# A change to a kernel

A Trainium2 kernel in raw Bass. Each change is traced through the code before it is run; then its result is given, and at the end why.

## The inputs

From the reference program:

~~~python
kernel_name = 'mk_prb_d1_jaxref_r8_664e59'
_drawn_inputs = setup_inputs
def setup_inputs(seed: int=0):
    np.random.seed(seed)
    _w = jnp.asarray
    def _L0_attn_setup():
        import jax, jax.numpy as jnp
        import numpy as np
        ALPHA = 0.99
        EMBED_DIM = 128
        SEQ_LEN = 256
        BATCH = 4
        key = jax.random.key(seed)
        k1, k2, k3 = jax.random.split(key, 3)
        x = jax.random.normal(k1, (BATCH, SEQ_LEN, EMBED_DIM), dtype=jnp.float32)
        scale = 1.0 / np.sqrt(EMBED_DIM)
        W_qkv = jax.random.uniform(k2, (3 * EMBED_DIM, EMBED_DIM), dtype=jnp.float32, minval=-scale, maxval=scale)
        b_qkv = jax.random.uniform(k3, (3 * EMBED_DIM,), dtype=jnp.float32, minval=-scale, maxval=scale)
        return {'x': x, 'W_qkv': W_qkv, 'b_qkv': b_qkv}
    _L0_attn_in = _L0_attn_setup()
    def _L0_ffn_setup():
        import jax, jax.numpy as jnp
        import numpy as np
        B, K, D = (128, 32, 128)
        E = 32
        H = int(D * 0.25)
        def _rsqrt_uniform(key, shape, d):
            bound = d ** (-0.5)
            return jax.random.uniform(key, shape, jnp.float32, -bound, bound)
        key = jax.random.key(seed)
        ks = jax.random.split(key, 7)
        return {'x': jax.random.normal(ks[0], (B, K, D), jnp.float32), 'router_w': _rsqrt_uniform(ks[1], (E, D), D), 'router_b': _rsqrt_uniform(ks[2], (E,), D), 'weights1': _rsqrt_uniform(ks[3], (E, D, H), H), 'bias1': _rsqrt_uniform(ks[4], (E, H), H), 'weights2': _rsqrt_uniform(ks[5], (E, H, D), D), 'bias2': _rsqrt_uniform(ks[6], (E, D), D)}
    _L0_ffn_in = _L0_ffn_setup()
    _d = {'L0_attn_x': _L0_attn_in['x'], 'L0_attn_W_qkv': _L0_attn_in['W_qkv'], 'L0_attn_b_qkv': _L0_attn_in['b_qkv'], 'L0_ffn_router_w': _L0_ffn_in['router_w'], 'L0_ffn_router_b': _L0_ffn_in['router_b'], 'L0_ffn_weights1': _L0_ffn_in['weights1'], 'L0_ffn_bias1': _L0_ffn_in['bias1'], 'L0_ffn_weights2': _L0_ffn_in['weights2'], 'L0_ffn_bias2': _L0_ffn_in['bias2']}
    _x0 = _d['L0_attn_x']
    _d['L0_attn_x'] = jax.random.normal(jax.random.fold_in(jax.random.key(seed), 1), (8, 256, 128), dtype=_x0.dtype)
    del _x0
    return _d
def setup_inputs(seed=0):
    import zlib
    import numpy as np
    out = dict(_drawn_inputs(seed))
    spreads = {}
    factors = {'L0_ffn_bias1': 8.0, 'L0_ffn_bias2': 3.534}
    for name, (base, spread) in spreads.items():
        noise = np.random.default_rng([zlib.crc32(name.encode()), seed]).standard_normal(out[name].shape)
        drawn = base * np.exp(spread * noise) if base else spread * noise
        out[name] = jnp.asarray(drawn.astype(out[name].dtype))
    for name, factor in factors.items():
        out[name] = (out[name] * factor).astype(out[name].dtype)
    return out
~~~

## The kernel

This version passes the check below. Parts that the changes do not touch are left out, as marked.

~~~python
from contextlib import ExitStack
import numpy as np
import concourse.bass as bass
from concourse import mybir
F32 = mybir.dt.float32
F32R = mybir.dt.float32r
BF16 = mybir.dt.bfloat16
ALU = mybir.AluOpType
ACT = mybir.ActivationFunctionType
AX = mybir.AxisListType
P = 128
D = 128
SEQ = 256
BATCH = 8
TOK = BATCH * SEQ
GT = 512
NG = TOK // GT
NT = GT // P
NS = GT // SEQ
E = 32
H = 32
EB = P // H
NB = E // EB
VW = D + E + 1
ALPHA = 0.99
EPS = 1e-5
WARM = 9
QUAD = 4
RP = QUAD
RH = NB
Q = QUAD
BR = 2 * E
HT = NT // 2
W1_ENDS = (QUAD, QUAD + 2, NB)
W2_ENDS = (QUAD, NB)
OFF = float(2.0 ** 120)
LOWEST = float(np.finfo(np.float32).min)
A_ID = 0
A_Q = A_ID + P
A_BQ = A_Q + D
A_BK = A_BQ + 1
A_K = A_BK + 1
A_ROW = A_K + D
A_W = A_ROW + VW
L_ROW = 0
L_DESC = L_ROW + VW
L_GATE = L_DESC + E
L_B2 = L_GATE + E // QUAD
L_B1 = L_B2 + D
L_UNIT = L_B1 + H
L_W = L_UNIT + NB
S_G = 0
S_W = S_G + D
S_U = S_W + 1
S_C = S_U + 1 + D
def decay_mask():
    j, i = np.arange(P)[:, None], np.arange(SEQ)[None, :]
    decay = np.float32(ALPHA) ** np.maximum(i - j, 0).astype(np.float32)
    return np.where(i >= j, decay / np.float32(np.sqrt(D)), 0).astype(np.float32)
def expert_gates():
    row, col = np.arange(P)[:, None], np.arange(E // QUAD)[None, :]
    own = (col // EB * QUAD + row // E) * EB + col % EB
    return np.where(row % E == own, OFF, -OFF).astype(np.float32)
def wait(eng, sem, value):
    if value > 0:
        eng.wait_ge(sem, value)
def build(nc, x_d, xT_d, early_d, late_d, w1_d, w2_d, mask_d, out_d):
    with ExitStack() as ctx:
        def sb(name, shape, dt=F32):
            return ctx.enter_context(nc.sbuf_tensor(name, shape, dt))
        def ps(name, shape=(P, GT), dt=F32):
            return ctx.enter_context(nc.psum_tensor(name, list(shape), dt))
        def sem(name):
            return ctx.enter_context(nc.semaphore(name))
        early = sb("early", [P, A_W])
        late = sb("late", [P, L_W])
# ... lines 77 to 80 left out
        w1_lo = sb("w1_lo", [P, E * H], F32R)
        w2 = sb("w2", [P, NB * D])
        w2_hi = sb("w2_hi", [P, NB * D], F32R)
        w2_lo = sb("w2_lo", [P, NB * D], F32R)
        row_w = early[:, A_ROW:A_W]
        row_b = late[:, L_ROW:L_DESC]
        g_hi = sb("g_hi", [P, D], F32R)
        g_lo = sb("g_lo", [P, D], F32R)
        u_col = sb("u_col", [P, 1])
        bqk = sb("bqk", [P, 1])
        ones = sb("ones", [P, P])
        minus_half = sb("minus_half", [P, NT])
        warm = sb("warm", [P, 1])
        b2_parts = sb("b2_parts", [P, D], F32R)
        b1_hi = sb("b1_hi", [P, H], F32R)
        gate = sb("gate", [P, NB // QUAD, EB, H], F32R)
        unit_hi = sb("unit_hi", [P, NB], F32R)
        unit_rest = sb("unit_rest", [P, NB])
        rest_out = sb("rest_out", [P, 1])
        rest_back = sb("rest_back", [P, 1])
        x = sb("x", [P, TOK])
        xT_hi = sb("xT_hi", [P, TOK], F32R)
        xT_lo = sb("xT_lo", [P, TOK], F32R)
        route = sb("route", [P, TOK], F32R)
# ... lines 105 to 131 left out
        hid_lo = sb("hid_lo", [P, RH, GT], F32R)
        ps_hid = [ps(f"ps_hid{i}") for i in range(RP)]
        ps_y = ps("ps_y")
        ps_t = ps("ps_t")
        ps_a = ps("ps_a")
        ps_b = ps("ps_b")
        x0_in, xrest_in, xT_in = [sem(name) for name in ("x0_in", "xrest_in", "xT_in")]
        early_in, late_in, mask_in = [sem(name) for name in ("early_in", "late_in", "mask_in")]
        w1_in, w2_in = [sem(name) for name in ("w1_in", "w2_in")]
        out_stored = sem("out_stored")
        ones_ready, half_set, bqk_ready, setup_mm, rowb_ready = [
            sem(name) for name in ("ones_ready", "half_set", "bqk_ready", "setup_mm", "rowb_ready")]
        warm_done = sem("warm_done")
        g_hi_ready, g_lo_ready, roww_ready, u_ready, ident_ready = [
            sem(name) for name in ("g_hi_ready", "g_lo_ready", "roww_ready", "u_ready", "ident_ready")]
        w1_hi_ready, w1_lo_ready, w2_hi_ready, w2_lo_ready = [
            sem(name) for name in ("w1_hi_ready", "w1_lo_ready", "w2_hi_ready", "w2_lo_ready")]
        b2_hi_ready, b2_ready, b1_ready, gate_ready, unit_ready, rest_mm, rest_ready = [
            sem(name) for name in ("b2_hi_ready", "b2_ready", "b1_ready", "gate_ready", "unit_ready",
                                   "rest_mm", "rest_ready")]
        stats_step, eps_ready, rstd_ready, xn_ready = [
            sem(name) for name in ("stats_step", "eps_ready", "rstd_ready", "xn_ready")]
        xT_mm, xT_ready, xT_late_ready, xT_hi_ready, xT_lo_ready = [
            sem(name) for name in ("xT_mm", "xT_ready", "xT_late_ready", "xT_hi_ready", "xT_lo_ready")]
        rows_mm, lean_ready, v_ready, v_hi_ready, v_lo_ready = [
            sem(name) for name in ("rows_mm", "lean_ready", "v_ready", "v_hi_ready", "v_lo_ready")]
        key_mm, key_ready, key_hi_ready, key_lo_ready = [
            sem(name) for name in ("key_mm", "key_ready", "key_hi_ready", "key_lo_ready")]
        argmax_step, onehot_ready, route_mm, route_ready = [
            sem(name) for name in ("argmax_step", "onehot_ready", "route_mm", "route_ready")]
        sc_mm, sc_ready, sc_hi_ready, sc_lo_ready = [
            sem(name) for name in ("sc_mm", "sc_ready", "sc_hi_ready", "sc_lo_ready")]
        att_mm, att_ready, out_ready, half_mm, half_ready = [
            sem(name) for name in ("att_mm", "att_ready", "out_ready", "half_mm", "half_ready")]
        hid_mm, hid_hi_ready, hid_lo_ready, hid_used = [
            sem(name) for name in ("hid_mm", "hid_hi_ready", "hid_lo_ready", "hid_used")]
        last = NG - 1
        def cols(t, n):
            return t[:, bass.ts(n, GT)]
        def half(t, h):
            return t[:, last * GT + h * GT // 2:last * GT + (h + 1) * GT // 2]
        def last_y(h):
            return (ps_y, ps_a)[h][:, 0:GT // 2]
        def first(h):
            return slice(h * GT // 2, (h + 1) * GT // 2)
        xk_first = [ps_t[:, 0:GT // 2], ps_y[:, 0:GT // 2]]
        set_up, set_up_late = ps_hid[QUAD - 1], ps_hid[QUAD - 2]
        def hid_bank(k):
            return ps_hid[k % RP][:]
        def route_bank(n):
            return ps_y if n == 0 else ps_t
        def piece_of(ends, piece):
            return slice((0, *ends)[piece] * P, ends[piece] * P)
        def pieces_for(ends, b):
            return 1 + sum(b >= end for end in ends)
        block = ctx.enter_context(nc.Block())
        @block.sync
        def _(sp):
            sp.dma_start(x[:, 0:GT], x_d[:, 0:GT]).then_inc(x0_in, 16)
            sp.wait_ge(x0_in, 16)
            sp.dma_start(w1[:], w1_d).then_inc(w1_in, 16)
            sp.dma_start(late[:], late_d).then_inc(late_in, 16)
            sp.dma_start(w2[:], w2_d).then_inc(w2_in, 16)
            sp.dma_start(mask[:], mask_d).then_inc(mask_in, 16)
            sp.dma_start(x[:, GT:], x_d[:, GT:]).then_inc(xrest_in, 16)
            sp.dma_start(x_byT[:], xT_d).then_inc(xT_in, 16)
            for n in range(last):
                sp.wait_ge(out_ready, n + 1)
                sp.dma_start(cols(out_d, n), cols(outT, n)).then_inc(out_stored, 16)
            for h in range(2):
                sp.wait_ge(half_ready, h + 1)
                sp.dma_start(half(out_d, h), half(outT, h)).then_inc(out_stored, 16)
            sp.wait_ge(out_stored, 16 * (NG + 1))
        @block.gpsimd
        def _(pool):
            pool.memset(ones[:], 1.0).then_inc(ones_ready, 1)
            pool.memset(minus_half[:], -0.5).then_inc(half_set, 1)
            def norm_scale(n):
                wait(pool, eps_ready, n + 2)
                pool.tensor_tensor(rstd[:], var_eps[:], minus_half[:], ALU.pow).then_inc(rstd_ready, 1)
            def norm_scale_first(h):
                tiles = slice(h * HT, (h + 1) * HT)
                wait(pool, eps_ready, h + 1)
                pool.tensor_tensor(rstd[:, tiles], var_eps[:, tiles], minus_half[:, tiles],
                                   ALU.pow).then_inc(rstd_ready, 1)
            def split_values(n):
                wait(pool, v_hi_ready, n + 1)
                wait(pool, att_mm, n - 1)
                pool.tensor_tensor(v_lo[n % 2][:], v[n % 2][:, 0:NT:2, :], v_hi[n % 2][:].bitcast(F32),
                                   ALU.subtract).then_inc(v_lo_ready, 1)
            def split_keys(n):
                wait(pool, key_hi_ready, n + 1)
                wait(pool, sc_mm, n)
                pool.tensor_tensor(keyT_lo[:], keyT[:, 0:NT:2, :], keyT_hi[:].bitcast(F32),
                                   ALU.subtract).then_inc(key_lo_ready, 1)
            def split_scores(n):
                wait(pool, sc_hi_ready, n + 1)
                wait(pool, att_mm, n)
                pool.tensor_tensor(sc0_lo[:], sc0[:], sc0_hi[:].bitcast(F32),
                                   ALU.subtract).then_inc(sc_lo_ready, 1)
            def split_w1(piece):
                w = piece_of(W1_ENDS, piece)
                wait(pool, w1_hi_ready, min(piece, 1) + 1)
                pool.tensor_tensor(w1_lo[:, w], w1[:, w], w1_hi[:, w].bitcast(F32),
                                   ALU.subtract).then_inc(w1_lo_ready, 1)
            def split_w2(piece):
                w = piece_of(W2_ENDS, piece)
                wait(pool, w2_hi_ready, piece + 1)
                pool.tensor_tensor(w2_lo[:, w], w2[:, w], w2_hi[:, w].bitcast(F32),
                                   ALU.subtract).then_inc(w2_lo_ready, 1)
# ... lines 242 to 244 left out
            split_w1(0)
            pool.wait_ge(gate_ready, 1)
            split_keys(0)
            split_w1(1)
            split_w1(2)
            norm_scale(1)
            pool.wait_ge(xn_ready, 2 * NT)
            split_w2(0)
            split_values(0)
# ... lines 254 to 266 left out
        def _(act):
            def hidden_hi(g, b):
                k = g * NB + b
                wait(act, hid_mm, k + 1)
                wait(act, hid_used, k + 1 - RH)
                act.activation(hid_hi[:, b, :], hid_bank(k), ACT.Relu).then_inc(hid_hi_ready, 1)
            def evacuate_x(n):
                wait(act, xT_mm, n + 2)
                act.activation(xT[n % 2][:], ps_t[:], ACT.Copy).then_inc(xT_ready, 1)
                act.activation(cols(xT_hi, n), ps_t[:], ACT.Copy).then_inc(xT_hi_ready, 1)
            def value_hi(n):
                wait(act, v_ready, 2 * n + 2)
                wait(act, att_mm, n - 1)
                act.activation(v_hi[n % 2][:], v[n % 2][:, 0:NT:2, :], ACT.Copy).then_inc(v_hi_ready, 1)
            def evacuate_keys(n):
                wait(act, key_mm, n + 1)
                wait(act, sc_mm, n)
                wait(act, key_lo_ready, n)
                act.activation(keyT[:], ps_t[:], ACT.Identity, bias=u_col[:]).then_inc(key_ready, 1)
                act.activation(keyT_hi[:], ps_t[:].rearrange("p (t k) -> p t k", t=NT)[:, 0:NT:2, :],
                               ACT.Identity, bias=u_col[:]).then_inc(key_hi_ready, 1)
            def evacuate_route(n):
                wait(act, route_mm, n + 1)
                act.activation(cols(route, n), route_bank(n)[:], ACT.Copy).then_inc(route_ready, 1)
            def scores_hi(n):
                wait(act, sc_ready, n + 1)
                wait(act, att_mm, n)
                act.activation(sc0_hi[:], sc0[:], ACT.Copy).then_inc(sc_hi_ready, 1)
            act.wait_ge(ones_ready, 1)
            act.activation(warm[:], ones[:, 0:1], ACT.Relu).then_inc(warm_done, 1)
            act.wait_ge(warm_done, 1)
            act.dma_start(early[:], early_d).then_inc(early_in, 16)
            act.wait_ge(setup_mm, 1)
            act.activation(row_w[:, D + E:VW], set_up[:, S_W:S_U], ACT.Copy).then_inc(roww_ready, 1)
            act.activation(u_col[:], set_up[:, S_U:S_U + 1], ACT.Copy).then_inc(u_ready, 1)
            act.activation(g_hi[:], set_up[:, 0:D], ACT.Copy).then_inc(g_hi_ready, 1)
            act.wait_ge(xT_mm, 1)
            act.activation(xT[0][:, 0:HT, :], xk_first[0], ACT.Copy).then_inc(xT_ready, 1)
            act.activation(xT_hi[:, first(0)], xk_first[0], ACT.Copy).then_inc(xT_hi_ready, 1)
            act.wait_ge(w1_in, 16)
            w1_early, w1_rest = slice(0, W1_ENDS[0] * P), slice(W1_ENDS[0] * P, E * H)
            act.activation(w1_hi[:, w1_early], w1[:, w1_early], ACT.Copy).then_inc(w1_hi_ready, 1)
            act.wait_ge(xT_late_ready, 1)
            act.activation(xT_hi[:, first(1)], xk_first[1], ACT.Copy).then_inc(xT_hi_ready, 1)
            act.wait_ge(setup_mm, 2)
            act.wait_ge(late_in, 16)
            act.activation(row_b[:, D + E:VW], set_up_late[:, 0:1], ACT.Copy).then_inc(rowb_ready, 1)
            act.activation(b1_hi[:], late[:, L_B1:L_UNIT], ACT.Copy).then_inc(b1_ready, 1)
            act.activation(unit_hi[:], late[:, L_UNIT:L_W], ACT.Copy).then_inc(b1_ready, 1)
            act.activation(b2_parts[:], late[:, L_B2:L_B1], ACT.Copy).then_inc(b2_hi_ready, 1)
            act.activation(w1_hi[:, w1_rest], w1[:, w1_rest], ACT.Copy).then_inc(w1_hi_ready, 1)
            act.wait_ge(u_ready, 1)
            evacuate_keys(0)
            evacuate_route(0)
            act.wait_ge(w2_in, 16)
            w2_early, w2_late = slice(0, W2_ENDS[0] * D), slice(W2_ENDS[0] * D, NB * D)
            act.activation(w2_hi[:, w2_early], w2[:, w2_early], ACT.Copy).then_inc(w2_hi_ready, 1)
            for g in range(NG):
                n = g + 1
                for b in range(QUAD):
                    hidden_hi(g, b)
                if g == 0:
                    act.activation(w2_hi[:, w2_late], w2[:, w2_late], ACT.Copy).then_inc(w2_hi_ready, 1)
                    value_hi(0)
                    act.wait_ge(rest_mm, 1)
                    act.activation(rest_out[:], ps_t[:, 0:1], ACT.Copy).then_inc(rest_ready, 1)
                    act.activation(rest_back[:], ps_t[:, 0:1], ACT.Copy, scale=-1.0).then_inc(rest_ready, 1)
                    scores_hi(0)
                if g < last:
                    evacuate_x(n)
                if g > 0:
                    scores_hi(g)
                for b in range(QUAD, NB):
                    hidden_hi(g, b)
                if g < last:
                    evacuate_route(n)
                    value_hi(n)
                    evacuate_keys(n)
        @block.vector
        def _(dve):
            def hidden_lo(g, b):
                k = g * NB + b
                wait(dve, hid_hi_ready, k + 1)
                dve.scalar_tensor_tensor(hid_lo[:, b, :], hid_bank(k), unit_rest[:, b:b + 1],
                                         hid_hi[:, b, :].bitcast(F32), ALU.max, ALU.subtract).then_inc(hid_lo_ready, 1)
            def norm_sums(n):
                for t in range(NT):
                    part = dve.bn_stats(stats[:, t, :], x[:, n * GT + t * P:n * GT + (t + 1) * P])
                part.then_inc(stats_step, 1)
            def norm_moments(n):
                wait(dve, stats_step, 2 * n + 3)
                for t in range(NT):
                    part = dve.bn_aggr(mv[:, t, :], stats[:, t, :])
                part.then_inc(stats_step, 1)
                wait(dve, stats_step, 2 * n + 4)
                wait(dve, rstd_ready, n + 1)
                dve.tensor_scalar(var_eps[:], mv[:, :, 1], EPS, None, ALU.add).then_inc(eps_ready, 1)
            def norm_stats_first(h):
                tiles = range(h * HT, (h + 1) * HT)
                for t in tiles:
                    part = dve.bn_stats(stats[:, t, :], x[:, t * P:(t + 1) * P])
                part.then_inc(stats_step, 1)
                wait(dve, stats_step, 2 * h + 1)
                for t in tiles:
                    part = dve.bn_aggr(mv[:, t, :], stats[:, t, :])
                part.then_inc(stats_step, 1)
                wait(dve, stats_step, 2 * h + 2)
                dve.tensor_scalar(var_eps[:, tiles.start:tiles.stop], mv[:, tiles.start:tiles.stop, 1], EPS, None,
                                  ALU.add).then_inc(eps_ready, 1)
            def norm_apply(n, tiles=range(NT)):
                wait(dve, rstd_ready, n + 2 if tiles.start == 0 and n > 0 else tiles.stop // HT)
                wait(dve, xT_mm, n + 1 if n > 0 else 0)
                for t in tiles:
                    dve.tensor_scalar(xn[:, t, :], x[:, n * GT + t * P:n * GT + (t + 1) * P],
                                      mv[:, t, 0:1], rstd[:, t:t + 1], ALU.subtract,
                                      ALU.mult).then_inc(xn_ready, 1)
            def split_x(n):
                wait(dve, xT_hi_ready, n + 2)
                dve.tensor_tensor(cols(xT_lo, n), ps_t[:], cols(xT_hi, n).bitcast(F32),
                                  ALU.subtract).then_inc(xT_lo_ready, 1)
            def evacuate_leanings(n):
                wait(dve, rows_mm, 2 * n + 2)
                for k, bank in enumerate((ps_a, ps_b)):
                    dve.tensor_tensor(lean[:, 2 * k:2 * k + 2],
                                      bank[:].rearrange("p (t c) -> p t c", t=2)[:, :, D + E],
                                      row_b[:, D + E:].broadcast_to([P, 2]), ALU.add).then_inc(lean_ready, 1)
            def build_gate():
                shape = [P, E // QUAD, H]
                dve.tensor_tensor(gate[:].rearrange("p q e h -> p (q e) h"),
                                  b1_hi[:].bitcast(F32).unsqueeze(1).broadcast_to(shape),
                                  late[:, L_GATE:L_B2].unsqueeze(2).broadcast_to(shape),
                                  ALU.min).then_inc(gate_ready, 1)
            def evacuate_values(n):
                wait(dve, rows_mm, 2 * n + 2)
                wait(dve, att_mm, n - 1)
                wait(dve, v_lo_ready, n - 1)
                for k, bank in enumerate((ps_a, ps_b)):
                    dve.tensor_tensor(v[n % 2][:, 2 * k:2 * k + 2, :],
                                      bank[:].rearrange("p (t c) -> p t c", t=2)[:, :, 0:D],
                                      row_b[:, 0:D].unsqueeze(1).broadcast_to([P, 2, D]),
                                      ALU.add).then_inc(v_ready, 1)
            def top_logits(n, k):
                wait(dve, rows_mm, 2 * n + k + 1)
                for t in (2 * k, 2 * k + 1):
                    bank = (ps_a, ps_b)[k]
                    c = (t % 2) * SEQ + D
                    part = dve.tensor_tensor_reduce(logits[:, t, :], bank[:, c:c + E], row_b[:, D:D + E], 1.0,
                                                    LOWEST, ALU.add, ALU.max, top[:, t:t + 1])
                if k == 1:
                    part.then_inc(argmax_step, 1)
            def rank_top(n):
                wait(dve, argmax_step, 4 * n + 1)
                dve.tensor_tensor(is_top[:], logits[:], top[:].unsqueeze(2).broadcast_to([P, NT, E]),
                                  ALU.is_equal).then_inc(argmax_step, 1)
                wait(dve, argmax_step, 4 * n + 2)
                dve.tensor_tensor(rank[:], is_top[:],
                                  late[:, L_DESC:L_GATE].unsqueeze(1).broadcast_to([P, NT, E]),
                                  ALU.mult).then_inc(argmax_step, 1)
                wait(dve, argmax_step, 4 * n + 3)
                dve.tensor_reduce(top_rank[:], rank[:], AX.X, ALU.max).then_inc(argmax_step, 1)
                wait(dve, argmax_step, 4 * n + 4)
                wait(dve, route_mm, n)
                dve.tensor_tensor(onehot[:], rank[:].unsqueeze(2).broadcast_to([P, NT, Q, E]),
                                  top_rank[:].unsqueeze(2).unsqueeze(3).broadcast_to([P, NT, Q, E]),
                                  ALU.is_equal).then_inc(onehot_ready, 1)
            def mask_scores(n):
                wait(dve, sc_mm, n + 1)
                wait(dve, lean_ready, 2 * n + 2)
                wait(dve, att_mm, n)
                wait(dve, sc_lo_ready, n)
# ... lines 437 to 440 left out
                for s in range(NS):
                    part = dve.scalar_tensor_tensor(sc1[:, s, :], ps_b[:, s * P:(s + 1) * P],
                                                    lean[:, 2 * s + 1:2 * s + 2], mask[:, 0:P],
                                                    ALU.add, ALU.mult)
                part.then_inc(sc_ready, 1)
            def add_attention(n):
                wait(dve, att_mm, n + 1)
                wait(dve, rest_ready, 2)
                dve.scalar_tensor_tensor(cols(attT, n), ps_t[:], rest_back[:], cols(x_byT, n), ALU.add,
                                         ALU.add).then_inc(att_ready, 1)
            def combine(g):
                wait(dve, att_ready, g + 1)
                wait(dve, hid_used, NB * (g + 1))
                dve.scalar_tensor_tensor(cols(outT, g), ps_y[:], rest_out[:], cols(attT, g), ALU.max,
                                         ALU.add).then_inc(out_ready, 1)
            def combine_half(h):
                if h == 0:
                    wait(dve, att_ready, NG)
                wait(dve, half_mm, h + 1)
                dve.scalar_tensor_tensor(half(outT, h), last_y(h), rest_out[:], half(attT, h), ALU.max,
                                         ALU.add).then_inc(half_ready, 1)
            def split_x_first(h):
                wait(dve, xT_hi_ready, h + 1)
                dve.tensor_tensor(xT_lo[:, first(h)], xk_first[h], xT_hi[:, first(h)].bitcast(F32),
                                  ALU.subtract).then_inc(xT_lo_ready, 1)
            dve.wait_ge(x0_in, 16)
            norm_stats_first(0)
# ... lines 468 to 479 left out
            top_logits(0, 0)
            split_x_first(1)
            top_logits(0, 1)
            rank_top(0)
            dve.wait_ge(b1_ready, 2)
            build_gate()
            dve.tensor_tensor(unit_rest[:], unit_hi[:].bitcast(F32), late[:, L_UNIT:L_W],
                              ALU.subtract).then_inc(unit_ready, 1)
            dve.wait_ge(b2_hi_ready, 1)
            low = slice(E, BR)
            dve.tensor_tensor(b2_parts[low, :], late[low, L_B2:L_B1], b2_parts[low, :].bitcast(F32),
                              ALU.subtract).then_inc(b2_ready, 1)
            dve.wait_ge(rowb_ready, 1)
            evacuate_leanings(0)
            evacuate_values(0)
# ... lines 495 to 505 left out
            for g in range(NG):
# ... lines 507 to 529 left out
                if g < last:
                    evacuate_leanings(n)
                    evacuate_values(n)
                if n < last:
                    norm_apply(n + 1)
            combine_half(0)
            combine_half(1)
        @block.tensor
        def _(pe):
            ident = early[:, A_ID:A_Q]
            pieces = [slice(h * GT // 2, (h + 1) * GT // 2) for h in range(2)]
            def hidden(g, b):
                k = g * NB + b
                w = slice(b * P, (b + 1) * P)
                acc = hid_bank(k)
                wait(pe, hid_lo_ready, k + 1 - RP)
                wait(pe, xT_lo_ready, g + 2)
                if g == 0:
                    wait(pe, w1_lo_ready, pieces_for(W1_ENDS, b))
                pe.matmul(acc, w1_hi[:, w], cols(xT_hi, g), start=True, stop=False)
                pe.matmul(acc, w1_hi[:, w], cols(xT_lo, g), start=False, stop=False)
                pe.matmul(acc, w1_lo[:, w], cols(xT_hi, g), start=False, stop=False)
            def lead_hidden():
                lead = [(ps_hid[b][:], slice(b * P, (b + 1) * P)) for b in range(QUAD)]
                wait(pe, w1_hi_ready, 1)
                wait(pe, xT_hi_ready, 2)
                wait(pe, rowb_ready, 1)
                wait(pe, g_lo_ready, 1)
                wait(pe, u_ready, 1)
                for acc, w in lead:
                    pe.matmul(acc, w1_hi[:, w], cols(xT_hi, 0), start=True, stop=False)
                key_products(0)
                for acc, w in lead:
                    pe.matmul(acc, w1_hi[:, w], cols(xT_lo, 0), start=False, stop=False)
                pe.wait_ge(ident_ready, 1)
                spread_route(0)
                wait(pe, w1_lo_ready, 1)
                for acc, w in lead:
                    pe.matmul(acc, w1_lo[:, w], cols(xT_hi, 0), start=False, stop=False)
            def quad_gates(g, q):
                wait(pe, route_ready, g + 1)
                wait(pe, gate_ready, 1)
                for i in range(QUAD):
                    rows = slice(i * E, (i + 1) * E)
                    pe.matmul(hid_bank(g * NB + q * QUAD + i), gate[rows, q].rearrange("p e h -> p (e h)"),
                              cols(route, g)[rows], start=False, stop=True).then_inc(hid_mm, 1)
            def rest_product():
                wait(pe, unit_ready, 1)
                wait(pe, w2_in, 16)
                wait(pe, key_hi_ready, 1)
                for b in range(NB):
                    part = pe.matmul(ps_t[:, 0:1], w2[:, b * D:(b + 1) * D], unit_rest[:, b:b + 1],
                                     start=b == 0, stop=b == NB - 1)
                part.then_inc(rest_mm, 1)
            def output(g, b):
                k = g * NB + b
                w = slice(b * D, (b + 1) * D)
                if b == 0:
                    wait(pe, out_ready, g)
                    wait(pe, route_ready, g + 1)
                    wait(pe, b2_ready, 1)
                    pe.matmul(ps_y[:], b2_parts[:], cols(route, g), start=True, stop=False)
                wait(pe, hid_hi_ready, k + 1)
                if g == 0:
                    wait(pe, w2_lo_ready, pieces_for(W2_ENDS, b))
                pe.matmul(ps_y[:], w2_hi[:, w], hid_hi[:, b, :], start=False, stop=False)
                pe.matmul(ps_y[:], w2_lo[:, w], hid_hi[:, b, :], start=False, stop=False)
                wait(pe, hid_lo_ready, k + 1)
                pe.matmul(ps_y[:], w2_hi[:, w], hid_lo[:, b, :], start=False,
                          stop=b == NB - 1).then_inc(hid_used, 1)
            def last_output(b):
                k = last * NB + b
                w = slice(b * D, (b + 1) * D)
                if b == 0:
                    wait(pe, out_ready, last)
                    wait(pe, sc_ready, NG)
                    for h in range(2):
                        pe.matmul(last_y(h), b2_parts[:], half(route, h), start=True, stop=False)
                wait(pe, hid_hi_ready, k + 1)
                if b < NB - 1:
                    for h, piece in enumerate(pieces):
                        pe.matmul(last_y(h), w2_hi[:, w], hid_hi[:, b, piece], start=False, stop=False)
                    for h, piece in enumerate(pieces):
                        pe.matmul(last_y(h), w2_lo[:, w], hid_hi[:, b, piece], start=False, stop=False)
                wait(pe, hid_lo_ready, k + 1)
                for h, piece in enumerate(pieces):
                    if b == NB - 1:
                        pe.matmul(last_y(h), w2_hi[:, w], hid_hi[:, b, piece], start=False, stop=False)
                        pe.matmul(last_y(h), w2_lo[:, w], hid_hi[:, b, piece], start=False, stop=False)
                    product = pe.matmul(last_y(h), w2_hi[:, w], hid_lo[:, b, piece], start=False,
                                        stop=b == NB - 1)
                    if b == NB - 1:
                        product.then_inc(half_mm, 1)
            def transpose_x(n):
                wait(pe, key_hi_ready, n)
                wait(pe, rest_ready, 2)
                for t in range(NT):
                    wait(pe, xn_ready, NT * n + t + 1)
                    part = pe.transpose(ps_t[:, t * P:(t + 1) * P], xn[:, t, :], ident)
                part.then_inc(xT_mm, 1)
            def transpose_first(h):
                for t in range(HT):
                    wait(pe, xn_ready, h * HT + t + 1)
                    part = pe.transpose(xk_first[h][:, t * P:(t + 1) * P], xn[:, h * HT + t, :], ident)
                part.then_inc(xT_mm, 1)
            def row_products(n):
                wait(pe, xT_ready, n + 1)
                wait(pe, sc_ready, n)
                for t in range(NT):
                    if n == 0 and t == HT:
                        wait(pe, xT_late_ready, 1)
                    bank = (ps_a, ps_b)[t // 2]
                    part = pe.matmul(bank[:, (t % 2) * SEQ:(t % 2) * SEQ + VW], xT[n % 2][:, t, :], row_w,
                                     start=True, stop=True)
                    if t % 2 == 1:
                        part.then_inc(rows_mm, 1)
            def spread_route(n):
                wait(pe, onehot_ready, n + 1)
                wait(pe, xT_lo_ready, n + 2)
                wait(pe, att_ready, n)
                for t in range(NT):
                    part = pe.matmul(route_bank(n)[:, t * P:(t + 1) * P],
                                     onehot[:, t].rearrange("p q e -> p (q e)"), ident_bf[:],
                                     start=True, stop=True)
                part.then_inc(route_mm, 1)
            def key_products(n):
                wait(pe, xT_lo_ready, n + 2)
                if n > 0:
                    wait(pe, route_ready, n + 1)
                pe.matmul(ps_t[:], g_hi[:], cols(xT_hi, n), start=True, stop=False)
                pe.matmul(ps_t[:], g_hi[:], cols(xT_lo, n), start=False, stop=False)
                pe.matmul(ps_t[:], g_lo[:], cols(xT_hi, n), start=False, stop=True).then_inc(key_mm, 1)
            def score_products(n):
                wait(pe, key_ready, n + 1)
                wait(pe, key_lo_ready, n + 1)
                wait(pe, lean_ready, 2 * n + 2)
                wait(pe, argmax_step, 4 * n + 1)
                wait(pe, v_ready, 2 * n + 2)
                for s in range(NS):
                    xs_hi = xT_hi[:, n * GT + s * SEQ:n * GT + (s + 1) * SEQ]
                    xs_lo = xT_lo[:, n * GT + s * SEQ:n * GT + (s + 1) * SEQ]
                    acc = ps_a[:, s * SEQ:(s + 1) * SEQ]
                    pe.matmul(acc, keyT_hi[:, s, :], xs_hi, start=True, stop=False)
                    pe.matmul(acc, keyT_hi[:, s, :], xs_lo, start=False, stop=False)
                    pe.matmul(acc, keyT_lo[:, s, :], xs_hi, start=False, stop=True)
                for s in range(NS):
                    part = pe.matmul(ps_b[:, s * P:(s + 1) * P], keyT[:, 2 * s + 1, :], xT[n % 2][:, 2 * s + 1, :],
                                     start=True, stop=True)
                part.then_inc(sc_mm, 1)
            def attention_products(n):
                wait(pe, sc_lo_ready, n + 1)
                wait(pe, v_lo_ready, n + 1)
                wait(pe, xT_lo_ready, min(n + 1, last) + 2)
                wait(pe, key_hi_ready, n + 1)
                for s in range(NS):
                    acc = ps_t[:, s * SEQ:(s + 1) * SEQ]
                    pe.matmul(acc, v_hi[n % 2][:, s, :], sc0_hi[:, s, :], start=True, stop=False)
                    pe.matmul(acc, v_hi[n % 2][:, s, :], sc0_lo[:, s, :], start=False, stop=False)
                    pe.matmul(acc, v_lo[n % 2][:, s, :], sc0_hi[:, s, :], start=False, stop=False)
                    part = pe.matmul(ps_t[:, s * SEQ + P:(s + 1) * SEQ], v[n % 2][:, 2 * s + 1, :], sc1[:, s, :],
                                     start=False, stop=True)
                part.then_inc(att_mm, 1)
            def keep_warm(count):
                for _ in range(count):
                    pe.matmul(ps_hid[0][:, 0:P], ones[:], ones[:], start=True, stop=True)
# ... lines 695 to 701 left out
            pe.wait_ge(bqk_ready, 1)
            pe.matmul(set_up_late[:, 0:1], ones[:], bqk[:], start=True, stop=True).then_inc(setup_mm, 1)
            keep_warm(1)
            transpose_first(1)
# ... lines 706 to 709 left out
            for g in range(NG):
                n = g + 1
                if g > 0:
                    output(g - 1, 4)
                    output(g - 1, 5)
                score_products(g)
                if g == 0:
                    rest_product()
                else:
                    if g < last:
                        transpose_x(n)
                    output(g - 1, 6)
                    output(g - 1, 7)
                hidden(g, 4)
                hidden(g, 5)
                hidden(g, 6)
                hidden(g, 7)
                if g == 0:
                    transpose_x(1)
                quad_gates(g, 1)
                write_y = output if g < last else (lambda _, b: last_output(b))
                if g > 0:
                    attention_products(g)
                    if g < last:
                        row_products(n)
                write_y(g, 0)
# ... lines 736 to 752 left out
def kernel(L0_attn_x, L0_attn_W_qkv, L0_attn_b_qkv, L0_ffn_router_w, L0_ffn_router_b,
# ... lines 754 to 777 left out
    aps = [nc.dram_tensor(k, v.shape, mybir.dt.from_np(v.dtype), kind="ExternalInput").ap()
           for k, v in data.items()]
    out = nc.dram_tensor("outT_d", (P, TOK), F32, kind="ExternalOutput").ap()
# ... lines 781 to 784 left out
~~~

## The check

Each version is built for the chip and then run in the instruction-level simulator with its race detector on. The run must end, and the outputs must be finite and agree with the reference within bounds. A version can fail by a data race, a semaphore race, a deadlock, NaN or inf, wrong values, a read of memory that it has not written, or a refusal by the build. The simulator fills memory that was never written with NaN and refuses most reads of bytes that still belong to an earlier tile.

## Change 1, to the kernel above

~~~diff
--- before.py
+++ after.py
@@ -87,6 +87,7 @@
         g_hi = sb("g_hi", [P, D], F32R)
         g_lo = sb("g_lo", [P, D], F32R)
         u_col = sb("u_col", [P, 1])
+        lean_b = sb("lean_b", [P, 1])
         bqk = sb("bqk", [P, 1])
         ones = sb("ones", [P, P])
         minus_half = sb("minus_half", [P, NT])
@@ -95,7 +96,7 @@
         b1_hi = sb("b1_hi", [P, H], F32R)
         gate = sb("gate", [P, NB // QUAD, EB, H], F32R)
         unit_hi = sb("unit_hi", [P, NB], F32R)
-        unit_rest = sb("unit_rest", [P, NB])
+        unit_rest = sb("unit_rest", [P, NB, 2], F32R)
         rest_out = sb("rest_out", [P, 1])
         rest_back = sb("rest_back", [P, 1])
         x = sb("x", [P, TOK])
@@ -309,8 +310,8 @@
             act.wait_ge(xT_late_ready, 1)
             act.activation(xT_hi[:, first(1)], xk_first[1], ACT.Copy).then_inc(xT_hi_ready, 1)
             act.wait_ge(setup_mm, 2)
+            act.activation(lean_b[:], set_up_late[:, 0:1], ACT.Copy).then_inc(rowb_ready, 1)
             act.wait_ge(late_in, 16)
-            act.activation(row_b[:, D + E:VW], set_up_late[:, 0:1], ACT.Copy).then_inc(rowb_ready, 1)
             act.activation(b1_hi[:], late[:, L_B1:L_UNIT], ACT.Copy).then_inc(b1_ready, 1)
             act.activation(unit_hi[:], late[:, L_UNIT:L_W], ACT.Copy).then_inc(b1_ready, 1)
             act.activation(b2_parts[:], late[:, L_B2:L_B1], ACT.Copy).then_inc(b2_hi_ready, 1)
@@ -347,7 +348,7 @@
             def hidden_lo(g, b):
                 k = g * NB + b
                 wait(dve, hid_hi_ready, k + 1)
-                dve.scalar_tensor_tensor(hid_lo[:, b, :], hid_bank(k), unit_rest[:, b:b + 1],
+                dve.scalar_tensor_tensor(hid_lo[:, b, :], hid_bank(k), unit_rest[:, b, 0:1].bitcast(F32),
                                          hid_hi[:, b, :].bitcast(F32), ALU.max, ALU.subtract).then_inc(hid_lo_ready, 1)
             def norm_sums(n):
                 for t in range(NT):
@@ -389,7 +390,7 @@
                 for k, bank in enumerate((ps_a, ps_b)):
                     dve.tensor_tensor(lean[:, 2 * k:2 * k + 2],
                                       bank[:].rearrange("p (t c) -> p t c", t=2)[:, :, D + E],
-                                      row_b[:, D + E:].broadcast_to([P, 2]), ALU.add).then_inc(lean_ready, 1)
+                                      lean_b[:].broadcast_to([P, 2]), ALU.add).then_inc(lean_ready, 1)
             def build_gate():
                 shape = [P, E // QUAD, H]
                 dve.tensor_tensor(gate[:].rearrange("p q e h -> p (q e) h"),
@@ -483,7 +484,8 @@
             rank_top(0)
             dve.wait_ge(b1_ready, 2)
             build_gate()
-            dve.tensor_tensor(unit_rest[:], unit_hi[:].bitcast(F32), late[:, L_UNIT:L_W],
+            dve.tensor_tensor(unit_rest[:], unit_hi[:].bitcast(F32).unsqueeze(2).broadcast_to([P, NB, 2]),
+                              late[:, L_UNIT:L_W].unsqueeze(2).broadcast_to([P, NB, 2]),
                               ALU.subtract).then_inc(unit_ready, 1)
             dve.wait_ge(b2_hi_ready, 1)
             low = slice(E, BR)
@@ -543,19 +545,17 @@
                 w = slice(b * P, (b + 1) * P)
                 acc = hid_bank(k)
                 wait(pe, hid_lo_ready, k + 1 - RP)
-                wait(pe, xT_lo_ready, g + 2)
-                if g == 0:
+                if g > 0 and b == 0:
+                    wait(pe, xT_lo_ready, g + 2)
+                if g == 0 and b in W1_ENDS:
                     wait(pe, w1_lo_ready, pieces_for(W1_ENDS, b))
                 pe.matmul(acc, w1_hi[:, w], cols(xT_hi, g), start=True, stop=False)
                 pe.matmul(acc, w1_hi[:, w], cols(xT_lo, g), start=False, stop=False)
                 pe.matmul(acc, w1_lo[:, w], cols(xT_hi, g), start=False, stop=False)
             def lead_hidden():
                 lead = [(ps_hid[b][:], slice(b * P, (b + 1) * P)) for b in range(QUAD)]
-                wait(pe, w1_hi_ready, 1)
-                wait(pe, xT_hi_ready, 2)
                 wait(pe, rowb_ready, 1)
                 wait(pe, g_lo_ready, 1)
-                wait(pe, u_ready, 1)
                 for acc, w in lead:
                     pe.matmul(acc, w1_hi[:, w], cols(xT_hi, 0), start=True, stop=False)
                 key_products(0)
@@ -567,18 +567,18 @@
                 for acc, w in lead:
                     pe.matmul(acc, w1_lo[:, w], cols(xT_hi, 0), start=False, stop=False)
             def quad_gates(g, q):
-                wait(pe, route_ready, g + 1)
-                wait(pe, gate_ready, 1)
+                if g == 0 and q == 0:
+                    wait(pe, gate_ready, 1)
+                    wait(pe, route_ready, 1)
                 for i in range(QUAD):
                     rows = slice(i * E, (i + 1) * E)
                     pe.matmul(hid_bank(g * NB + q * QUAD + i), gate[rows, q].rearrange("p e h -> p (e h)"),
                               cols(route, g)[rows], start=False, stop=True).then_inc(hid_mm, 1)
             def rest_product():
                 wait(pe, unit_ready, 1)
-                wait(pe, w2_in, 16)
-                wait(pe, key_hi_ready, 1)
+                wait(pe, w2_hi_ready, 2)
                 for b in range(NB):
-                    part = pe.matmul(ps_t[:, 0:1], w2[:, b * D:(b + 1) * D], unit_rest[:, b:b + 1],
+                    part = pe.matmul(ps_t[:, 0:2], w2_hi[:, b * D:(b + 1) * D], unit_rest[:, b, :],
                                      start=b == 0, stop=b == NB - 1)
                 part.then_inc(rest_mm, 1)
             def output(g, b):
@@ -586,15 +586,14 @@
                 w = slice(b * D, (b + 1) * D)
                 if b == 0:
                     wait(pe, out_ready, g)
-                    wait(pe, route_ready, g + 1)
-                    wait(pe, b2_ready, 1)
+                    if g == 0:
+                        wait(pe, b2_ready, 1)
                     pe.matmul(ps_y[:], b2_parts[:], cols(route, g), start=True, stop=False)
-                wait(pe, hid_hi_ready, k + 1)
-                if g == 0:
+                wait(pe, hid_lo_ready, k + 1)
+                if g == 0 and (b == 0 or b in W2_ENDS):
                     wait(pe, w2_lo_ready, pieces_for(W2_ENDS, b))
                 pe.matmul(ps_y[:], w2_hi[:, w], hid_hi[:, b, :], start=False, stop=False)
                 pe.matmul(ps_y[:], w2_lo[:, w], hid_hi[:, b, :], start=False, stop=False)
-                wait(pe, hid_lo_ready, k + 1)
                 pe.matmul(ps_y[:], w2_hi[:, w], hid_lo[:, b, :], start=False,
                           stop=b == NB - 1).then_inc(hid_used, 1)
             def last_output(b):
@@ -602,16 +601,14 @@
                 w = slice(b * D, (b + 1) * D)
                 if b == 0:
                     wait(pe, out_ready, last)
-                    wait(pe, sc_ready, NG)
                     for h in range(2):
                         pe.matmul(last_y(h), b2_parts[:], half(route, h), start=True, stop=False)
-                wait(pe, hid_hi_ready, k + 1)
+                wait(pe, hid_lo_ready, k + 1)
                 if b < NB - 1:
                     for h, piece in enumerate(pieces):
                         pe.matmul(last_y(h), w2_hi[:, w], hid_hi[:, b, piece], start=False, stop=False)
                     for h, piece in enumerate(pieces):
                         pe.matmul(last_y(h), w2_lo[:, w], hid_hi[:, b, piece], start=False, stop=False)
-                wait(pe, hid_lo_ready, k + 1)
                 for h, piece in enumerate(pieces):
                     if b == NB - 1:
                         pe.matmul(last_y(h), w2_hi[:, w], hid_hi[:, b, piece], start=False, stop=False)
@@ -621,10 +618,10 @@
                     if b == NB - 1:
                         product.then_inc(half_mm, 1)
             def transpose_x(n):
-                wait(pe, key_hi_ready, n)
-                wait(pe, rest_ready, 2)
+                if n == 1:
+                    wait(pe, rest_ready, 2)
+                wait(pe, xn_ready, NT * (n + 1))
                 for t in range(NT):
-                    wait(pe, xn_ready, NT * n + t + 1)
                     part = pe.transpose(ps_t[:, t * P:(t + 1) * P], xn[:, t, :], ident)
                 part.then_inc(xT_mm, 1)
             def transpose_first(h):
@@ -633,8 +630,9 @@
                     part = pe.transpose(xk_first[h][:, t * P:(t + 1) * P], xn[:, h * HT + t, :], ident)
                 part.then_inc(xT_mm, 1)
             def row_products(n):
+                if n == 1:
+                    wait(pe, sc_ready, 1)
                 wait(pe, xT_ready, n + 1)
-                wait(pe, sc_ready, n)
                 for t in range(NT):
                     if n == 0 and t == HT:
                         wait(pe, xT_late_ready, 1)
@@ -644,8 +642,8 @@
                     if t % 2 == 1:
                         part.then_inc(rows_mm, 1)
             def spread_route(n):
-                wait(pe, onehot_ready, n + 1)
-                wait(pe, xT_lo_ready, n + 2)
+                if n == 0:
+                    wait(pe, onehot_ready, 1)
                 wait(pe, att_ready, n)
                 for t in range(NT):
                     part = pe.matmul(route_bank(n)[:, t * P:(t + 1) * P],
@@ -653,17 +651,15 @@
                                      start=True, stop=True)
                 part.then_inc(route_mm, 1)
             def key_products(n):
-                wait(pe, xT_lo_ready, n + 2)
-                if n > 0:
+                if n == 0:
+                    wait(pe, xT_lo_ready, 2)
+                else:
                     wait(pe, route_ready, n + 1)
                 pe.matmul(ps_t[:], g_hi[:], cols(xT_hi, n), start=True, stop=False)
                 pe.matmul(ps_t[:], g_hi[:], cols(xT_lo, n), start=False, stop=False)
                 pe.matmul(ps_t[:], g_lo[:], cols(xT_hi, n), start=False, stop=True).then_inc(key_mm, 1)
             def score_products(n):
-                wait(pe, key_ready, n + 1)
                 wait(pe, key_lo_ready, n + 1)
-                wait(pe, lean_ready, 2 * n + 2)
-                wait(pe, argmax_step, 4 * n + 1)
                 wait(pe, v_ready, 2 * n + 2)
                 for s in range(NS):
                     xs_hi = xT_hi[:, n * GT + s * SEQ:n * GT + (s + 1) * SEQ]
@@ -677,10 +673,9 @@
                                      start=True, stop=True)
                 part.then_inc(sc_mm, 1)
             def attention_products(n):
+                if n < last:
+                    wait(pe, xT_lo_ready, n + 3)
                 wait(pe, sc_lo_ready, n + 1)
-                wait(pe, v_lo_ready, n + 1)
-                wait(pe, xT_lo_ready, min(n + 1, last) + 2)
-                wait(pe, key_hi_ready, n + 1)
                 for s in range(NS):
                     acc = ps_t[:, s * SEQ:(s + 1) * SEQ]
                     pe.matmul(acc, v_hi[n % 2][:, s, :], sc0_hi[:, s, :], start=True, stop=False)
@@ -713,15 +708,15 @@
                     output(g - 1, 4)
                     output(g - 1, 5)
                 score_products(g)
-                if g == 0:
-                    rest_product()
-                else:
+                if g > 0:
                     if g < last:
                         transpose_x(n)
                     output(g - 1, 6)
                     output(g - 1, 7)
                 hidden(g, 4)
                 hidden(g, 5)
+                if g == 0:
+                    rest_product()
                 hidden(g, 6)
                 hidden(g, 7)
                 if g == 0:
~~~

### Trace

1. The diff in order:
 - `lean_b` [P,1] is added. `unit_rest` becomes [P,NB,2] F32R.
 - ACT copies the lean bias to `lean_b` before `late_in`, instead of into `row_b`'s last column.
 - `hidden_lo` takes `unit_rest[:, b, 0:1].bitcast(F32)`. `evacuate_leanings` reads `lean_b`. The `unit_rest` subtract writes doubled columns.
 - `hidden`, `lead_hidden` and `quad_gates` lose waits on `xT_lo_ready`, `w1_lo_ready`, `w1_hi_ready`, `xT_hi_ready`, `u_ready`, `route_ready` and `gate_ready`.
 - `rest_product` uses `w2_hi`, two columns of `ps_t` and `w2_hi_ready` 2.
 - `output` and `last_output` wait on `hid_lo_ready` first and lose `route_ready`, `hid_hi_ready` and `sc_ready`.
 - `transpose_x`, `row_products`, `spread_route`, `key_products`, `score_products` and `attention_products` lose or move waits.
 - In group 0 `rest_product` moves after `hidden(0, 5)`.

2. Lean bias. `lean_b` is written by ACT after `setup_mm` 2, and DVE reads it after `dve.wait_ge(rowb_ready, 1)`. The old destination column is now filled only by the `late` DMA, and the printed readers of `row_b` take 0:D and D:D+E. Does losing `late_in` behind `rowb_ready` expose `evacuate_values(0)`? DVE has already waited `b1_ready` 2, which ACT raises after `act.wait_ge(late_in, 16)`, so the bytes have landed. No exposure there.

3. `unit_rest`. The tile is 8*2*4 = 64 bytes per partition. Output [P,8,2] matches both broadcast inputs. The pointer scalar is [P,1] and F32 after the bitcast. In `rest_product`, the stationary `w2_hi` and the moving `unit_rest[:, b, :]` are both F32R, K=128, N=2, into 8 bytes of `ps_t`. ACT reads column 0. Eight products use start at b=0 and stop at b=7. All operands are legal SBUF inputs with a PSUM output.

4. Could the numbers move? An unchosen expert has a large negative accumulator, so `hid_hi` = 0 and `hid_lo` = `unit_rest`. `output` then adds `w2_hi` times it. The `w2_hi` form of the rest product cancels that same term. The rounding touches only a residue of a rounding, and both users read the same rounded value. The difference is far below the rest of the arithmetic.

5. Does the moved `rest_product` deadlock? It needs `w2_hi_ready` 2, which ACT raises after `hidden_hi(0, 0..3)`, needing `hid_mm` 1 to 4. Those come from quad_gates(0, 0), which must lie in unprinted lines before the PE loop. `hidden(0, 4)` and `hidden(0, 5)` need `hid_lo_ready` 1 and 2, which need `hid_hi_ready` 1 and 2. ACT then runs `value_hi(0)` (v_ready 2) and waits `rest_mm` 1. None of these needs the rest product. `scores_hi(0)` follows it, but its consumer `attention_products(0)` comes after `quad_gates(0, 1)` or later. No cycle is found.

6. Is `ps_t` free for that write once `key_hi_ready` 1 is dropped? `score_products(0)` waited `key_lo_ready` 1, and Pool raised it after `wait(pool, key_hi_ready, 1)`. The key reads are finished. `transpose_x(1)` keeps `rest_ready` 2, covering both ACT reads.

7. `lead_hidden`. `rowb_ready` 1 is incremented by an ACT instruction issued after those for `w1_hi_ready` 1, `xT_hi_ready` 2, `u_ready` and `g_hi_ready`. The Trainium skill gives ScalarE a strict FIFO queue, so its completion covers them. It also covers the read of `set_up_late` = `ps_hid[2]`. `g_lo_ready` remains. `key_products(0)` waits `xT_lo_ready` 2 before the low products.

8. Weight pieces. W1_ENDS = (4, 6, 8): b=4 waits for 2, b=6 waits for 3, and b=5, 7 follow in order on PE. Piece 1 on Pool waited `w1_hi_ready` 2. W2_ENDS = (4, 8): b=0 waits for 1, b=4 for 2. b=4 of group 0 runs in trip g=1 as `output(0, 4)`, where the parameter is still 0, so the wait is issued.

9. `output`. `hid_lo_ready` k+1 implies `hid_hi_ready` k+1 through DVE's own wait. The two products moved behind it increment nothing, so liveness is unchanged. `route_ready` g+1: `score_products(g)` waits `key_lo_ready` g+1, and ACT evacuates keys g after route g, so `quad_gates(g, 1)` and `output(g, 0)` are ordered. For g=0, `quad_gates(0, 0)` waits 1, which also frees `ps_y`. Whether quad_gates(n, 0) follows key_products(n) for n>0 lies in left-out lines.

10. `score_products`. `key_ready` precedes `key_hi_ready` on ACT and so is inside `key_lo_ready`. `lean_ready` 2n+2 precedes `v_ready` 2n+2, since DVE issues `evacuate_leanings` before `evacuate_values`. For n=0 both `top_logits` also precede them. For n>0 `top_logits` is in unprinted DVE lines.

11. `row_products(n)` and `last_output`. For n=1 `sc_ready` 1 is kept. For n=2, 3 `attention_products(n-1)` runs just before on PE and waits `sc_lo_ready` n. Pool needs `sc_hi_ready` n, and ACT needs `sc_ready` n. For `last_output(0)`, `attention_products(3)` waits `sc_lo_ready` 4, hence `sc_ready` 4, before `ps_a` is written. `ps_y` keeps `out_ready` 3.

12. `transpose_x`. Counts: group n completes `xn_ready` at 4(n+1), so 8, 12, 16. `norm_apply` waits only for the previous transpose, so waiting for all four tiles at once blocks nothing. The `key_hi_ready` n drop is covered by `key_lo_ready` g+1 = n in `score_products(g)`.

13. `attention_products(n)`. `xT_lo_ready` n+3 for n<3 protects `ps_t` after the transpose. For n=3 nothing new was transposed and the value 5 was seen earlier. `key_hi_ready` is inside step 10's chain. Is `v_lo_ready` n+1 inside `sc_lo_ready` n+1? It holds if Pool issues `split_values(n)` before `split_scores(n)`; for n=0 `split_values(0)` is the last printed start-up call, and no split_scores is printed ahead of it. The Pool loop is left out.

14. `spread_route(n)`. For n=0 `onehot_ready` 1 stays. `xT_lo_ready` 2 was met in `key_products(0)`. For n>0 only `att_ready` n remains. It implies `attention_products(n-1)` and hence `xT_lo_ready` n+2. Does it imply `onehot_ready` n+1? Only if DVE issues `rank_top(n)` before `add_attention(n-1)`. Both calls are in left-out lines, so the printed text neither closes nor breaks this.

15. `hidden(g, b)` for g>0: `xT_lo_ready` g+2 is waited at b=0, and by step 13 `attention_products(g-1)` requests the same value. `key_products(n)` gets it through `route_ready` n+1, since the route product follows `att_ready` n.

16. Weighing. Every dropped wait whose surroundings are printed is implied by a kept one, and the counts match. The riskiest new access is the `onehot` read in `spread_route(n)` for n>0, ordered only by `wait(pe, att_ready, n)`; its closing order is unseen. Next is `v_lo` under `sc_lo_ready`. A data race there would be the first failure. No printed line shows one, so a pass is forecast.

Verdict before the run: it passes the check (chance of passing: 83 in 100).

### Result

The version passed the check. It also gave the right result on a Trainium2 chip.

## Why change 1 passed

A near version failed with a data race:

~~~text
PsumBankConflict: PSUM bank conflict (core 0): DVE READ(ps_b) and the earlier PE WRITE(ps_b) both use PSUM bank 7, partitions 0-31, and nothing orders them: the earlier instruction is PE instruction #72 and engine DVE is only synchronized with PE instructions through #52.
Prior Instruction I-718 :  PE Matmult out=[dt.float32@ps_b_set+510:[[512, 128], [1, 2]]] in=[dt.float32r@unit_rest_set+14:[[16, 128], [1, 2]], dt.float32r@w2_hi_set+896:[[1024, 128], [1, 128]]] start_tensor_calc=False stop_tensor_calc=True tile_size=(128, 128) tile_position=(0, 0)  update:S[rest_mm]++1
[cut]
~~~

From that version to this one:

~~~diff
--- before.py
+++ after.py
@@ -54,5 +54,4 @@
 S_U = S_W + 1
 S_C = S_U + 1 + D
-REST = GT - 2
 def decay_mask():
     j, i = np.arange(P)[:, None], np.arange(SEQ)[None, :]
@@ -331,8 +330,8 @@
                     act.activation(w2_hi[:, w2_late], w2[:, w2_late], ACT.Copy).then_inc(w2_hi_ready, 1)
                     value_hi(0)
+                    act.wait_ge(rest_mm, 1)
+                    act.activation(rest_out[:], ps_t[:, 0:1], ACT.Copy).then_inc(rest_ready, 1)
+                    act.activation(rest_back[:], ps_t[:, 0:1], ACT.Copy, scale=-1.0).then_inc(rest_ready, 1)
                     scores_hi(0)
-                    act.wait_ge(rest_mm, 1)
-                    act.activation(rest_out[:], ps_b[:, REST:REST + 1], ACT.Copy).then_inc(rest_ready, 1)
-                    act.activation(rest_back[:], ps_b[:, REST:REST + 1], ACT.Copy, scale=-1.0).then_inc(rest_ready, 1)
                 if g < last:
                     evacuate_x(n)
@@ -580,5 +579,5 @@
                 wait(pe, w2_hi_ready, 2)
                 for b in range(NB):
-                    part = pe.matmul(ps_b[:, REST:REST + 2], w2_hi[:, b * D:(b + 1) * D], unit_rest[:, b, :],
+                    part = pe.matmul(ps_t[:, 0:2], w2_hi[:, b * D:(b + 1) * D], unit_rest[:, b, :],
                                      start=b == 0, stop=b == NB - 1)
                 part.then_inc(rest_mm, 1)
@@ -620,4 +619,6 @@
                         product.then_inc(half_mm, 1)
             def transpose_x(n):
+                if n == 1:
+                    wait(pe, rest_ready, 2)
                 wait(pe, xn_ready, NT * (n + 1))
                 for t in range(NT):
@@ -715,8 +716,9 @@
                 hidden(g, 4)
                 hidden(g, 5)
+                if g == 0:
+                    rest_product()
                 hidden(g, 6)
                 hidden(g, 7)
                 if g == 0:
-                    rest_product()
                     transpose_x(1)
                 quad_gates(g, 1)
~~~

The riskiest edit is `rest_product`, which moved past `hidden(0, 5)` and dropped its own `key_hi_ready` wait.

In the near version the product wrote `ps_b[:, REST:REST + 2]`, columns 510 and 511. The message names that write, PE #72, and a DVE read of `ps_b` in bank 7 synchronized only through PE #52. The read's call is not named. It is likely `mask_scores(0)`, which waits `sc_mm` 1 and reads `ps_b` columns 0 to 255, while the product comes after `score_products(0)`. Disjoint columns do not help: the message and the Trainium skill's PSUM page both judge by bank and 32-partition quadrant.

This version writes `ps_t[:, 0:2]`, where each neighbour is ordered.
- Before the write, `score_products(0)` waits `key_lo_ready` 1. Pool raises it only after `key_hi_ready` 1, so ACT's key reads are over. The earlier DVE read in `split_x_first(0)` is over too, because `key_products(0)` waits `xT_lo_ready` 2.
- The ACT reads wait `rest_mm` 1.
- After them, `transpose_x(1)` waits `rest_ready` 2, so `split_x(1)`, behind `xT_hi_ready` 3, comes later. `add_attention` waits `rest_ready` 2 as well.

The kernel before the change also used `ps_t`, protected by the direct `key_hi_ready` wait and the same `rest_ready` wait.

The trace in hindsight. The forecast was right. Step 6 decided it: it found the path through `key_lo_ready` 1 and the kept `rest_ready` 2, though it did not list the DVE readers of `ps_t`.

Step 12 is false in "`norm_apply` waits only for the previous transpose": it also waits `rstd_ready` n + 2. Step 9's "ACT evacuates keys g after route g" is false at g=0, where `evacuate_keys(0)` is issued first; the step covers that group separately through `quad_gates(0, 0)`.

Steps 5, 9, 10, 13 and 14 leaned on left-out lines. The pass shows no race in the simulator for `onehot` under `att_ready` or `v_lo` under `sc_lo_ready`; their issue orders remain unprinted.

To carry over. When a small product is put into a shared PSUM bank or its waits are thinned, list every engine that touches that bank in the same quadrants before and after it, whatever the columns, and find the kept wait that orders each.
